# A change to a kernel

A Trainium2 kernel in raw Bass. Each change is traced through the code before it is run; then its result is given, and at the end why.

## The inputs

The reference program's inputs, by name, type and shape:

~~~text
x: float32 [64, 128, 128]
ctx_512: float32 [64, 120, 64]
L0_xattn_Wq: float32 [128, 128]
L0_xattn_Wkv: float32 [256, 64]
L0_xattn_Wo: float32 [128, 128]
L0_ffn_Wr: float32 [8, 128]
L0_ffn_br: float32 [8]
L0_ffn_W1: float32 [8, 512, 128]
L0_ffn_b1: float32 [8, 512]
L0_ffn_W2: float32 [8, 128, 512]
L0_ffn_b2: float32 [8, 128]
L1_xattn_ln1_g: float32 [128]
L1_xattn_ln1_b: float32 [128]
L1_xattn_ln2_g: float32 [128]
L1_xattn_ln2_b: float32 [128]
L1_xattn_a1_wq: float32 [16, 128, 32]
L1_xattn_a1_wk: float32 [16, 128, 32]
L1_xattn_a1_wv: float32 [16, 128, 32]
L1_xattn_a1_li1_w: float32 [512, 128]
L1_xattn_a1_li1_b: float32 [128]
L1_xattn_a1_lnx_g: float32 [128]
L1_xattn_a1_lnx_b: float32 [128]
L1_xattn_a1_lny_g: float32 [128]
L1_xattn_a1_lny_b: float32 [128]
L1_xattn_a1_ln3_g: float32 [128]
L1_xattn_a1_ln3_b: float32 [128]
L1_xattn_a1_li2_w: float32 [128, 512]
L1_xattn_a1_li2_b: float32 [512]
L1_xattn_a1_li3_w: float32 [512, 128]
L1_xattn_a1_li3_b: float32 [128]
L1_xattn_a2_wq: float32 [16, 128, 32]
L1_xattn_a2_wk: float32 [16, 64, 32]
L1_xattn_a2_wv: float32 [16, 64, 32]
L1_xattn_a2_li1_w: float32 [512, 128]
L1_xattn_a2_li1_b: float32 [128]
L1_xattn_a2_lnx_g: float32 [128]
L1_xattn_a2_lnx_b: float32 [128]
L1_xattn_a2_lny_g: float32 [64]
L1_xattn_a2_lny_b: float32 [64]
L1_xattn_a2_ln3_g: float32 [128]
L1_xattn_a2_ln3_b: float32 [128]
L1_xattn_a2_li2_w: float32 [128, 512]
L1_xattn_a2_li2_b: float32 [512]
L1_xattn_a2_li3_w: float32 [512, 128]
L1_xattn_a2_li3_b: float32 [128]
L1_ffn_router_w: float32 [128, 64]
L1_ffn_w1: float32 [64, 128, 128]
L1_ffn_w2: float32 [64, 64, 128]
~~~

## The kernel

This version passes the check below. Parts that the changes do not touch are left out, as marked.

~~~python
import concourse.bass as bass
from concourse import mybir
from contextlib import ExitStack
F32 = mybir.dt.float32
BF16 = mybir.dt.bfloat16
I32 = mybir.dt.int32
U32 = mybir.dt.uint32
ALU = mybir.AluOpType
ACT = mybir.ActivationFunctionType
AX = mybir.AxisListType
P = 128
TOK = 128
CTX = 120
LAT = 64
HEADS = 16
NG = 4
D0 = 8
D1 = 32
E0, FF0 = 8, 512
E1, TOPK, CAP, I1 = 64, 4, 128, 64
SCALE = float(D1) ** -0.5
EPS = 1e-5
def positive(n):
    return not isinstance(n, int) or n > 0
class Unit:
    def __init__(self, base, i, per, r):
        self.base, self.i, self.per, self.r = base, i, per, r
    def count(self, each, k=0):
        return self.i * (self.per * each) + ((self.base + self.r) * each + k)
    def shift(self, d):
        return Unit(self.base, self.i, self.per, self.r + d)
def build_program(nc, t, out, NB=64):
    NTOK = NB * TOK
    TILES0 = NB + E0
# ... lines 35 to 44 left out
    y127_d = nc.dram_tensor("y127_d", (E1, P), F32).ap()
    ctx = ExitStack()
    with ctx:
        def sb(name, shape, dt=F32):
            return ctx.enter_context(nc.sbuf_tensor(name, shape, dt))
        def sem(name):
            return ctx.enter_context(nc.semaphore(name))
        xres = sb("xres", [P, NB, P])
# ... lines 53 to 61 stand in the diff
        cst_i = sb("cst_i", [P, CSTI_WIDTH], I32)
        ident = cst[:, 0:128]
        ones32 = cst[:, 128:160]
        iota64 = cst[:, 160:224]
        slot0 = cst[:, 224:232]
        kmask = cst[:, 232:236]
        neghalf = cst[:, 236:237]
        tilenum = cst[0:1, 238:238 + TILES0]
# ... lines 70 to 91 left out
        kbd = sb("kbd", [P, NG, 512])
        v_all = sb("vS", [P, 1024 + 32])
        vS = v_all[:, 0:1024].rearrange("p (a w) -> p a w", a=2)
        prob = sb("prob", [P, 2, 512])
        pT = sb("pT", [P, 2, 512])
# ... lines 97 to 103 left out
        cstat = sb("cstat", [CTX, NB, 2])
        crs = sb("crs", [CTX, NB])
        yT = sb("yT", [P, P])
        cT = yT[0:LAT, 0:CTX]
        denT = sb("denT", [P, 512])
        yb = sb("yb", [P, 2, P])
        tmp = sb("tmp", [P, P])
        xx = sb("xx", [P, P])
# ... lines 112 to 118 stand in the diff
        ssb = zeros
        xp = sb("xp", [P, 2, P])
        z3 = sb("z3", [P, P])
        z3T = sb("z3T", [P, P])
        xnS = sb("xnS", [P, 2, P])
        xnT = sb("xnT", [P, P])
        st_h, st_x, st_c, st_3, st_n = (sb(n, [P, 10]) for n in
                                        ("st_h", "st_x", "st_c", "st_3", "st_n"))
        lg = sb("lg", [P, E1])
# ... lines 128 to 150 left out
        RING = 8
        RC = 8
        ids = denT[:, 0:TILES0].bitcast(I32)
        xg = qT[:, :, :].rearrange("p a (b d) -> p (a b) d", d=P)
        yS = vS[:, :, :].rearrange("p a (b d) -> p (a b) d", d=P)
# ... lines 156 to 162 stand in the diff
        nt_i = sb("nt_i", [1, E0], I32)
        nt_f = sb("nt_f", [1, E0])
        ends = sb("ends", [1, E0])
        etile, stile, btile = (rS[0:1, at:at + TILES0] for at in (0, P, 2 * P))
        etile_i = sb("etile_i", [1, TILES0], I32)
        base_i = sb("base_i", [1, TILES0], I32)
# ... lines 169 to 177 stand in the diff
        nm_part = [nm.rearrange("p (g k) -> p g k", g=NG)[:, :, 4 * k:4 * k + 4] for k in range(3)]
        nm_up = nm.bitcast(BF16).rearrange("p (k o) -> p k o", o=2)[:, :, 1]
        nm_upper = [nm_up.rearrange("p (g k) -> p g k", g=NG)[:, :, 4 * k:4 * k + 4] for k in range(2)]
        nm3T = sb("nm3T", [P, P], BF16)
# ... lines 182 to 191 left out
        core = ctx.enter_context(nc.psum_tensor("core", [P, 4, 512], F32))
        bank = [core[:, i, :] for i in range(4)]
        bank += [ctx.enter_context(nc.psum_tensor(f"bank{i}", [P, 512], F32)) for i in range(4, 8)]
# ... lines 195 to 200 left out
        s_ffnw = sem("s_ffnw")
# ... lines 202 to 210 left out
        s_score, s_nm, s_nmt, s_nmT = sem("s_score"), sem("s_nm"), sem("s_nmt"), sem("s_nmT")
        s_scoreT, s_pexp, s_pmask = sem("s_scoreT"), sem("s_pexp"), sem("s_pmask")
        s_den, s_denT = sem("s_den"), sem("s_denT")
# ... lines 214 to 220 stand in the diff
        s_z, s_c = sem("s_z"), sem("s_c")
        s_ht = sem("s_ht")
        s_zT = sem("s_zT")
# ... lines 224 to 255 left out
        s_gt, s_gT = sem("s_gt"), sem("s_gT")
        s_hps, s_h = sem("s_hps"), sem("s_h")
        s_htr, s_hT = sem("s_htr"), sem("s_hT")
        s_yps, s_y = sem("s_yps"), sem("s_y")
# ... lines 260 to 320 left out
        def earlier(i, k, d):
            return not isinstance(i, int) or i * RING + k >= d
# ... lines 323 to 326 left out
        def _(sp):
# ... lines 328 to 335 left out
            sp.dma_start(ctx_sb[:, 0:FIRST, :], c_v[:, 0:FIRST, :]).then_inc(s_x[0], 16)
# ... lines 337 to 339 left out
            sp.dma_start(br0[:, :], t["br0"].partition_broadcast(P)).then_inc(s_load0, 16)
            def load_rest():
                sp.dma_start(xres[:, FIRST:NB, :], x_v[:, FIRST:NB, :]).then_inc(s_x[1], 16)
                sp.dma_start(ctx_sb[:, FIRST:NB, :], c_v[:, FIRST:NB, :]).then_inc(s_x[1], 16)
# ... lines 344 to 348 left out
            def load_vectors(a):
                for n, dst in (("li1b", li1b), ("li3b", li3b), ("g_ln", g_ln), ("b_ln", b_ln)):
                    sp.dma_start(dst[a][:, :], t[f"{n}{a}"].partition_broadcast(P)).then_inc(s_load, 16)
# ... lines 352 to 362 left out
            xs1_v = xs1_d.rearrange("(p e) c -> p e c", e=E1)
            def start_rows1(k):
                e = slice(8 * k, 8 * k + 8)
                sp.dma_start(xs1_v[:, e, 0:P], zeros[:, :].unsqueeze(1).to_broadcast([P, 8, P]))\
                    .then_inc(s_init1, 16)
            def start_pads1():
                sp.dma_start(xs1_v[:, :, P:P + 2],
                             padlist1[:, :].bitcast(F32).rearrange("p (e c) -> p e c", c=2)).then_inc(s_init1, 16)
# ... lines 371 to 381 stand in the diff
            def half_a(at):
                u = at(0)
                if u and u.batch == 0:
# ... lines 385 to 403 left out
            for e in range(E0):
                at = sp.value_load(filled_i[0:1, e:e + 1], min_val=0, max_val=E0 * REGION0)
                n = 9 if e == E0 - 1 else 1
                sp.dma_start(xs_d[bass.ds(at, n * P), :].rearrange("(p a) d -> p a d", a=n),
                             zeros[:, :].unsqueeze(1).to_broadcast([P, n, P])).then_inc(s_pad, 16)
# ... lines 409 to 411 left out
            sp.wait_ge(s_pad, 16 * E0)
            def tile_ids(i, k, more):
# ... lines 414 to 418 left out
                sp.dma_start(ids[:, j:j + 1], list0_d[bass.ds(at, P), :]).then_inc(s_ids[k], 16)
# ... lines 420 to 422 left out
                sp.dma_start(xg[:, k, :], xs_d[bass.ds(at, P), :]).then_inc(s_ids[k], 16)
            ring_rounds(sp, TILES0, tile_ids, lambda last: None)
            for k in range(RING):
                sp.wait_ge(s_ysc[k], 16 * (TILES0 // RING))
            sp.wait_ge(s_y, TILES0)
# ... lines 428 to 443 left out
            def load_rows1(j):
                if positive(n := j // RING):
                    sp.wait_ge(s_ysc[j % RING], 16 * (TILES0 // RING + n))
# ... lines 447 to 458 left out
            for k in range(RING):
                sp.wait_ge(s_yld[k], 16 * (E1 // RING))
            for q in range(2):
                sp.dma_start(y127[E1 * q:E1 * q + E1, :], y127_d).then_inc(s_y127d, 16)
            for k in range(RING):
                sp.wait_ge(s_ysc[k], 16 * ((TILES0 + E1) // RING))
# ... lines 465 to 488 left out
        def _(pe):
            mm, tr = nc.tensor.matmul, nc.tensor.transpose
# ... lines 491 to 543 left out
            def half_a(at):
# ... lines 545 to 547 left out
                if h:
                    pe.wait_ge(s_z, h.n(1, 1))
                    tr(m0[:, 0:P], zS[:, :], ident)
                    tr(m0[0:LAT, P:P + CTX], ctx_sb[:, h.batch, :], ident[0:CTX, 0:CTX]).then_inc(s_ht, 1)
# ... lines 552 to 561 left out
                if t3:
                    pe.wait_ge(s_xn, t3.n(1, 1))
                    tr(m0[:, 256:384], xnR[:, t3.batch % 4, :], ident).then_inc(s_xnt, 1)
# ... lines 565 to 570 left out
                if u:
# ... lines 572 to 575 left out
                    tr(obank[:, P:2 * P], nma[:, 16:P + 16], ident).then_inc(s_anmt, 1)
# ... lines 577 to 595 left out
            pe.wait_ge(s_ffnw, 288)
            def tokens_in(u, q):
                k, i = u.r % RING, u.i + u.r // RING
                if u.base:
                    pe.wait_ge(s_g[k], i * 16 + 16)
                else:
                    pe.wait_ge(s_ids[k], i * 32 + 32)
                if positive(n := u.count(1, -1)):
                    pe.wait_ge(s_gT, n)
                tr(bank[q][:, 0:P], xg1[:, k, 0:P] if u.base else xg[:, k, :], ident).then_inc(s_gt, 1)
            def expert(eng, i, k):
                return eng.value_load(etile_i[0:1, bass.ds(i * RING + k, 1)], min_val=0,
# ... lines 608 to 617 stand in the diff
            def tile0(i, k, more):
                u = Unit(0, i, RING, k)
                q = k % 2
# ... lines 621 to 629 stand in the diff
                    out0(u.shift(-2), q, expert(pe, i, k - 2))
                if i * RING + k + 2 < TILES0:
                    tokens_in(u.shift(2), q)
            def end0(last):
                for k in (RING - 2, RING - 1):
                    out0(Unit(0, last, RING, k), k % 2, expert(pe, last, k))
            for k in range(2):
                tokens_in(Unit(0, 0, RING, k), k)
            ring_rounds(pe, TILES0, tile0, end0)
# ... lines 639 to 689 left out
            def half_b(at):
# ... lines 691 to 704 left out
                if t4 and t4.a:
                    pe.wait_ge(s_xn, t4.gb(1, 1))
                    tr(m0[:, 256:384], xnS[:, t4.bs, :], ident).then_inc(s_xnt, 1)
# ... lines 708 to 727 left out
                if u:
                    pe.wait_ge(s_nm, u.l(1, 1))
                    mm(m0[:, 0:P], nm_up, identb[:, :], start=True, stop=True).then_inc(s_nmt, 1)
# ... lines 731 to 734 left out
                if t2:
# ... lines 736 to 738 left out
                    tr(m0[:, 384:512], z3[:, :], ident).then_inc(s_z3t, 1)
# ... lines 740 to 765 left out
                if h:
                    pe.wait_ge(s_k, h.n(1, 1))
                    mm(dbank[0:h.T, :], y[:, :], wv[h.a][0:h.rk, :], start=True, stop=True)\
# ... lines 769 to 771 left out
            def glu_t(u, q):
                pe.wait_ge(s_h, u.count(1, 1))
                pe.wait_ge(s_hT, u.count(1, -1))
                pe.nop(nofuse=True)
                tr(bank[4 + q][:, 0:P], glu[:, q, :], ident).then_inc(s_htr, 1)
            def over_t(u, j):
                pe.wait_ge(s_hT, u.count(1, -1))
                if positive(j):
                    pe.wait_ge(s_poT, j)
                tr(bank[4][:, P:2 * P], pover[:, 2 * j:2 * j + 2, :].rearrange("p b e -> p (b e)"), ident)\
                    .then_inc(s_pot, 1)
            def out1(u, q, i, k):
                pe.wait_ge(s_hT, u.count(1, 1))
                pe.wait_ge(s_y, u.count(1, -1))
                if positive(n := Unit(0, u.i, RING, u.r).count(1, -1)):
                    pe.wait_ge(s_yl, n)
                mm(bank[6 + q][:, 0:P], h0T[:, q, 0:P],
                   w2_1[:, bass.ds(i * (RING // 2) + k // 2, 1), :].rearrange("p o h -> p (o h)"),
                   start=True, stop=True).then_inc(s_yps, 1)
            def tile1(i, k, more):
                u = Unit(TILES0, i, RING, k)
                q = k % 2
                pe.wait_ge(s_gT, u.count(1, 1))
                pe.wait_ge(s_h, u.count(1, -1))
# ... lines 796 to 815 stand in the diff
                u = Unit(0, i, RC, k)
                q, b = k % 2, i * RC + k
                if positive(n := u.count(1, -1)):
                    pe.wait_ge(s_acc, n)
                rows = slice(E1 * q, E1 * q + E1)
                mm(bank[2 + q][:, 0:P], pover[rows, b - q:b - q + 2, :].rearrange("p b e -> p (b e)"),
# ... lines 822 to 825 left out
        def _(act):
            af = nc.scalar.activation
            act.wait_ge(s_x[0], 32)
            def half_a(at):
                u, t, t3, h = at(0), at(-1), at(-3), at(1)
                if h:
                    act.wait_ge(s_ht, h.n(1, 1))
                    af(cT[:, :], m0[0:LAT, P:P + CTX], ACT.Copy)
                    af(zT[:, :], m0[:, 0:P], ACT.Copy).then_inc(s_zT, 1)
                    act.wait_ge(s_qps, h.n(1, 1))
                    for q in range(2):
                        last = af(qT[:, h.slot, q * P:(q + 1) * P], m1[:, 0:P], ACT.Identity,
                                  bias=zeros[:, 0:1], scale=qmask[:, q:q + 1])
                    last.then_inc(s_q, 1)
                if t3:
                    act.wait_ge(s_xnt, t3.n(1, 1))
                    af(xnT[:, :], m0[:, 256:384], ACT.Copy).then_inc(s_xnT, 1)
                if h:
                    for j in range(4):
                        last = af(kT2[:, h.slot, j * CTX:(j + 1) * CTX], m1[:, P:P + CTX], ACT.Identity,
                                  bias=kone[:, j:j + 1], scale=kmask[:, j:j + 1])
                    last.then_inc(s_k, 1)
                if u:
                    act.wait_ge(s_acols, u.n(1, 1))
                    for k in range(2):
                        dst = pTmb[k][0:CTX, :, :] if u.slot else pTb[0:CTX, 2 * k:2 * k + 2, :]
                        af(dst, core[0:CTX, 2 * k:2 * k + 2, :], ACT.Exp).then_inc(s_aexp, 1)
                if h:
                    if t:
                        act.wait_ge(s_aval, t.n(1, 1))
                    at_v = 512 * h.slot
                    af(v_all[0:CTX, at_v:at_v + 544].rearrange("p (g w) -> p g w", g=NG)[:, :, 0:P]
                       .rearrange("p g (j c) -> p g j c", j=4)[:, :, :, 0:D0],
# ... lines 859 to 877 stand in the diff
            act.wait_ge(s_ffnw, 288)
            weights0(0)
            weights0(1)
            ring_rounds(act, TILES0, tile0, lambda last: None)
            def inputs_b(h):
                act.wait_ge(s_ht, h.n(1, 1))
                if positive(n := h.l(1, 0)):
                    act.wait_ge(s_vps, n)
                if h.a:
                    af(cT[:, :], m0[0:LAT, P:P + CTX], ACT.Identity,
                       bias=cols[0:LAT, 1, 3:4], scale=cols[0:LAT, 1, 2:3])
# ... lines 889 to 892 left out
            def half_b(at):
                u, t2, t4, t5, h = at(0), at(-2), at(-4), at(-5), at(1)
                if t4 and t4.a:
# ... lines 896 to 898 left out
                    af(xnT[:, :], m0[:, 256:384], ACT.Copy).then_inc(s_xnT, 1)
                if h:
                    inputs_b(h)
                if u:
                    act.wait_ge(s_nmt, u.l(1, 1))
                    af(nm3T[:, :], m0[:, 0:P], ACT.Copy).then_inc(s_nmT, 1)
                if h:
                    act.wait_ge(s_kps, h.l(1, 1))
                    af(kT2[:, h.slot, 0:4 * h.T], dbank[:, 0:4 * h.T], ACT.Copy).then_inc(s_k, 1)
# ... lines 908 to 919 left out
                if h:
                    act.wait_ge(s_qps, h.n(1, 1))
                    af(qT[:, h.slot, :], obank[:, :], ACT.Copy).then_inc(s_q, 1)
                if t5 and t5.a:
                    act.wait_ge(s_v8, t5.b(1, 1))
                    af(expl[:, :], lg[:, :], ACT.Exp, bias=nv0[:, :], accum_out=esum[:, :])
                    af(e4[:, :], v8[:, 0:TOPK], ACT.Exp, bias=nv0[:, :]).then_inc(s_el, 1)
                if h:
# ... lines 928 to 930 left out
                    af(vS[0:h.T, h.slot, :], dbank[0:h.T, :], ACT.Copy).then_inc(s_v, 1)
                if t2:
                    act.wait_ge(s_li2, t2.l(1, 1))
                    for c in range(4):
                        last = af(hT[:, c * P:(c + 1) * P], m1[:, c * P:(c + 1) * P], ACT.Gelu,
                                  bias=b2c[t2.a][:, c:c + 1])
                    last.then_inc(s_gelu, 1)
                if t5 and t5.a:
                    act.wait_ge(s_xn, t5.gb(1, 1))
                    if positive(n := t5.pair(64)):
                        act.wait_ge(s_sc1[t5.bs], n)
                    af(xpay[:, t5.bs, :, 0:P], xnS[:, t5.bs, :].unsqueeze(1).to_broadcast([P, TOPK, P]), ACT.Copy)\
                        .then_inc(s_xpay, 1)
            pipeline_b(act, half_b)
            def silu_part(u, q):
# ... lines 946 to 962 stand in the diff
            ring_rounds(act, E1, tile1, end1)
        @block.gpsimd
        def _(pool):
            g_ = nc.gpsimd
            def rstd(st, added, n, rows=P, a=1.0, c=EPS):
                g_.tensor_scalar(st[0:rows, 8:9], st[0:rows, 7:8], a, c, ALU.mult, ALU.add).then_inc(added, 1)
                pool.wait_ge(added, n)
                pool.nop(nofuse=True)
                return g_.tensor_tensor(st[0:rows, 9:10], st[0:rows, 8:9], neghalf[0:rows, :], ALU.pow)
# ... lines 972 to 975 left out
            def half_a(at):
                t2, t5, h2 = at(-2), at(-5), at(2)
                if h2:
                    pool.wait_ge(s_hvar, h2.n(1, 1))
                    pool.nop(nofuse=True)
                    rstd(st_h, s_hadd, h2.n(1, 1)).then_inc(s_hrstd, 1)
# ... lines 982 to 992 left out
                if t2:
# ... lines 994 to 1001 left out
                    if positive(n := t2.n(1, -1)):
                        pool.wait_ge(s_xnt, n)
                        pool.nop(nofuse=True)
                    normalise(xnR[:, t2.batch % 4, :], xres[:, t2.batch, :], st_n).then_inc(s_xn, 1)
            pipeline_a(pool, half_a)
            def scatter(u, k, dst, at, src):
                pool.wait_ge(s_y, u.count(1, 1))
                pool.nop(nofuse=True)
                g_.indirect_dma_start(out=dst, out_offset=bass.IndirectOffsetOnAxis(
# ... lines 1011 to 1030 stand in the diff
            pool.wait_ge(s_init1, 16 * 9)
            def mask_pair(u, k):
                pool.wait_ge(s_pexp, u.l(2, k + 1))
                pool.nop(nofuse=True)
                if k == 0 and positive(n := u.l(1, 0)):
                    pool.wait_ge(s_val, n)
                    pool.nop(nofuse=True)
                g_.affine_select(out=pTmb[k][:, :, :].rearrange("p g (c s) -> p (g c) s", c=4),
# ... lines 1039 to 1050 left out
            def half_b(at):
                u, t, t2, t3, t6, t7, t8, h2 = (at(0), at(-1), at(-2), at(-3), at(-6), at(-7),
                                                at(-8), at(2))
                if t2:
                    g_.tensor_tensor(ssa[:, :], xxb[:, t2.ring, :], xo[:, :], ALU.add).then_inc(s_ssa, 1)
                    pool.wait_ge(s_ssa, t2.l(1, 1))
                    pool.nop(nofuse=True)
                    if t2.a:
                        g_.tensor_tensor(ssb[:, :], ssa[:, :], xres[:, t2.batch, :], ALU.add).then_inc(s_ssb, 1)
# ... lines 1060 to 1069 left out
                if h2:
                    pool.wait_ge(s_hvar, h2.n(1, 1))
                    pool.nop(nofuse=True)
                    if h2.a:
                        rstd(st_h, s_hadd, h2.n(1, 1)).then_inc(s_hrstd, 1)
                    else:
                        rstd(st_h, s_hadd, h2.n(1, 1), a=1.0 + EPS, c=EPS * EPS).then_inc(s_hrstd, 1)
# ... lines 1077 to 1084 left out
                if h2:
                    pool.wait_ge(s_xvar, h2.l(1, 1))
                    pool.nop(nofuse=True)
                    rstd(st_x, s_xadd, h2.l(1, 1)).then_inc(s_xrstd, 1)
# ... lines 1089 to 1092 left out
                    normalise(zS[:, :], xx[:, :], st_x).then_inc(s_z, 1)
# ... lines 1094 to 1098 left out
                if t:
                    pool.wait_ge(s_3var, t.l(1, 1))
                    pool.nop(nofuse=True)
                    rstd(st_3, s_3add, t.l(1, 1)).then_inc(s_3rstd, 1)
# ... lines 1103 to 1105 left out
            def step_c(i, k):
# ... lines 1107 to 1112 left out
                g_.tensor_tensor(csum2[:, k % 2, 0:256], cb[k][:, 0:256], cb[k][:, 256:512],
                                 ALU.add).then_inc(s_cs, 1)
# ... lines 1115 to 1117 left out
        def _(dve):
            v_ = nc.vector
            def after():
                dve.drain()
            def copy(o, i):
                return v_.tensor_copy(o, i)
# ... lines 1124 to 1155 left out
            def dest_a(v):
# ... lines 1157 to 1167 left out
                v_.tensor_reduce(dest[:, s, 0:1], posw[:, 0:E0], AX.X, ALU.max).then_inc(s_dest, 1)
# ... lines 1169 to 1191 left out
            def half_a(at):
# ... lines 1193 to 1201 left out
                if h2:
# ... lines 1203 to 1205 left out
                    normalise(zS[:, :], xres[:, h2.batch, :], st_h).then_inc(s_z, 1)
# ... lines 1207 to 1221 left out
                if t3:
# ... lines 1223 to 1225 left out
                    v_.tensor_tensor(lg[:, 0:E0], dbank[:, 0:E0], br0[:, :], ALU.add).then_inc(s_lg, 1)
# ... lines 1227 to 1230 left out
            copy(filled_i[:, :], count0[0:1, :]).then_inc(s_filled, 1)
# ... lines 1232 to 1248 left out
            after()
            v_.tensor_tensor(btile[:, :], tilenum, stile[:, :], ALU.subtract)
            after()
            v_.tensor_scalar(stile[:, :], etile[:, :], float(REGION0), None, ALU.mult)
            after()
            v_.scalar_tensor_tensor(base_i[:, :], btile[:, :], float(P), stile[:, :], ALU.mult, ALU.add)
            copy(etile_i[:, :], etile[:, :]).then_inc(s_map, 1)
            dve.wait_ge(s_load, 16 * N_LOADS)
# ... lines 1257 to 1321 stand in the diff
            def first_rows(h):
                s, b = h.bs, h.batch
                dve.wait_ge(s_y0[s], h.pair(16) + 16)
                v_.tensor_tensor(xres[:, b, :], xres[:, b, :], yb[:, s, :], ALU.add).then_inc(s_x2, 1)
            def first_stats(h):
                if h.a == 0:
                    dve.wait_ge(s_x2, h.b(1, 1))
                    v_.bn_stats(st_h[:, 0:6], xres[:, h.batch, :]).then_inc(s_ln, 1)
                else:
                    v_.bn_stats(st_h[:, 0:6], xp[:, h.bs, :]).then_inc(s_ln, 1)
            def first_mean(h):
                dve.wait_ge(s_ln, h.l(4, 1))
                v_.bn_aggr(st_h[:, 6:8], st_h[:, 0:6]).then_inc(s_hvar, 1)
            def centre(h):
                src = xp[:, h.bs, :] if h.a else xres[:, h.batch, :]
                dve.wait_ge(s_hvar, h.n(1, 1))
                v_.scalar_tensor_tensor(tmp[:, :], src, st_h[:, 6:7], g_ln[h.a][:, :],
                                        ALU.subtract, ALU.mult).then_inc(s_ln, 1)
            def second_rows(h):
# ... lines 1341 to 1344 left out
                v_.scalar_tensor_tensor(xx[:, :], tmp[:, :], st_h[:, 9:10], b_ln[h.a][:, :],
                                        ALU.mult, ALU.add).then_inc(s_ln, 1)
            def second_stats(h):
                dve.wait_ge(s_ln, h.l(4, 3))
                v_.bn_stats(st_x[:, 0:6], xx[:, :]).then_inc(s_ln, 1)
            def second_mean(h):
                dve.wait_ge(s_ln, h.l(4, 4))
                v_.bn_aggr(st_x[:, 6:8], st_x[:, 0:6]).then_inc(s_xvar, 1)
# ... lines 1353 to 1360 left out
            def spread_reciprocals(t):
                dve.wait_ge(s_spread, t.l(2, 1))
                v_.transpose(out=rS[:, :].rearrange("p (h x) -> p h x", x=D1),
                             in_=rd[:, :].unsqueeze(2).to_broadcast([P, HEADS, D1])).then_inc(s_spread, 1)
            def attended(t):
                dve.wait_ge(s_spread, t.l(2, 2))
                dve.wait_ge(s_val, t.l(1, 1))
                v_.tensor_tensor(oT[:, t.slot, :], obank[:, :], rS[:, :], ALU.mult).then_inc(s_oTb, 1)
# ... lines 1369 to 1372 left out
            def top_index(v):
# ... lines 1374 to 1376 left out
                v_.tensor_scalar(nv0[:, :], v8[:, 0:1], -1.0, None, ALU.mult).then_inc(s_v8, 1)
# ... lines 1378 to 1386 left out
            def positions(v):
                v_.tensor_tensor(pos[:, :], m1[:, 256:256 + E1], count1[:, :], ALU.add).then_inc(s_place, 1)
# ... lines 1389 to 1393 left out
            def overflow(v):
                v_.scalar_tensor_tensor(over[:, :], pos[:, :], float(CAP), mask_b[:, :],
                                        ALU.is_ge, ALU.mult).then_inc(s_pos, 1)
                dve.wait_ge(s_el, v.b(1, 1))
                v_.reciprocal(rsum[:, :], esum[:, :]).then_inc(s_place, 1)
            def slots(v):
                s = v.bs
                dve.wait_ge(s_pos, v.b(1, 1))
                v_.tensor_tensor(oh4s[:, :, :], oh4[:, :, :],
                                 posw[:, :].unsqueeze(1).to_broadcast([P, TOPK, E1]), ALU.mult).then_inc(s_place, 1)
# ... lines 1404 to 1426 left out
            def half_b(at):
# ... lines 1428 to 1440 left out
                if t2:
                    dve.wait_ge(s_3rstd, t2.l(1, 1))
                    normalise(z3[:, :], xo[:, :], st_3).then_inc(s_z3, 1)
# ... lines 1444 to 1451 left out
                if t3:
# ... lines 1453 to 1455 left out
                    v_.tensor_tensor(dst, m1[:, 0:P], ss[:, t3.slot, :], ALU.add).then_inc(s_sum, 1)
                if t4:
                    copy(lg[:, :], m1[:, 128:192]).then_inc(s_lg, 1)
# ... lines 1459 to 1466 left out
                if t3 and t3.a:
                    dve.wait_ge(s_sum, t3.l(1, 1))
                    v_.bn_stats(st_n[:, 0:6], xres[:, t3.batch, :]).then_inc(s_n6, 1)
# ... lines 1470 to 1473 left out
                if t3 and t3.a:
                    dve.wait_ge(s_n6, t3.b(1, 1))
                    v_.bn_aggr(st_n[:, 6:8], st_n[:, 0:6]).then_inc(s_nvar, 1)
# ... lines 1477 to 1500 left out
                if t3 and t3.a:
# ... lines 1502 to 1504 left out
                    v_.scalar_tensor_tensor(xnS[:, t3.bs, :], xres[:, t3.batch, :], st_n[:, 6:7],
                                            st_n[:, 9:10].to_broadcast([P, P]),
                                            ALU.subtract, ALU.mult).then_inc(s_xn, 1)
                if t:
# ... lines 1509 to 1515 left out
                    v_.bn_stats(st_3[:, 0:6], xo[:, :])
                    after()
                    v_.bn_aggr(st_3[:, 6:8], st_3[:, 0:6]).then_inc(s_3var, 1)
            pipeline_b(dve, half_b)
            def gate(u, q):
                dve.wait_ge(s_sil, Unit(0, u.i, RING, u.r).count(1, 1))
                if positive(n := Unit(0, u.i, RING, u.r).count(1, -1)):
# ... lines 1523 to 1532 stand in the diff
                    .then_inc(s_poT, 1)
            def result1(i, k, d):
                u, k = Unit(TILES0, i, RING, k - d), (k - d) % RING
                dve.wait_ge(s_yps, u.count(1, 1))
                dve.wait_ge(s_ysc[k], slot_uses(i, u.r, 0) * 16 + 16 * (TILES0 // RING))
                dve.nop(nofuse=True)
                v_.tensor_scalar(yS1[:, k, :], bank[6 + k % 2][:, 0:P], xg1[:, k, P + 1:P + 2], None,
# ... lines 1540 to 1561 stand in the diff
                q = k % 2
                dve.wait_ge(s_ov, u.count(1, 1))
                v_.tensor_tensor(acc[:, k, :],
                                 xres[:, bass.ds(i * RC + k, 1), :].rearrange("p o d -> p (o d)"),
                                 bank[2 + q][:, 0:P], ALU.add).then_inc(s_acc, 1)
                dve.wait_ge(s_cs, u.count(1, 1))
                v_.tensor_tensor(acc2[:, k, :], csum2[:, q, 0:P], csum2[:, q, P:2 * P], ALU.add)
                after()
# ... lines 1570 to 1604 left out
def layouts(np, a):
    c = np.ascontiguousarray
    o = {"x": a["x"], "ctx": a["ctx_512"]}
    NB = a["x"].shape[0]
# ... lines 1609 to 1639 left out
def kernel(**inputs):
# ... lines 1641 to 1645 left out
    NB = a["x"].shape[0]
# ... lines 1647 to 1653 left out
~~~

## The check

Each version is built for the chip and then run in the instruction-level simulator with its race detector on. The run must end, and the outputs must be finite and agree with the reference within bounds. A version can fail by a data race, a semaphore race, a deadlock, NaN or inf, wrong values, a read of memory that it has not written, or a refusal by the build. The simulator fills memory that was never written with NaN and refuses most reads of bytes that still belong to an earlier tile.

## Change 1, to the kernel above

~~~diff
--- before.py
+++ after.py
@@ -53,9 +53,10 @@
         ctx_sb = sb("ctx_sb", [CTX, NB, LAT])
         pover = sb("pover", [P, NB, E1])
         big = sb("big", [P, 12288])
-        w1T0 = big[:, 0:4096].rearrange("p (e f) -> p e f", e=E0)
-        w2T0 = big[:, 4096:8192].rearrange("p (e c d) -> p e c d", e=E0, c=4)
-        b1T0 = big[:, 8192:8192 + 4 * E0].rearrange("p (e c) -> p e c", e=E0)
+        W1X = 512 + 4 + P
+        w1x0 = big[:, 0:E0 * W1X].rearrange("p (e f) -> p e f", e=E0)
+        w2T0 = big[:, E0 * W1X:E0 * W1X + 4096].rearrange("p (e c d) -> p e c d", e=E0, c=4)
+        w1S = big[:, 9248:9248 + 4 * W1X].rearrange("p (a f) -> p a f", a=4)
         w1_1 = big[:, 0:8192].rearrange("p (e f) -> p e f", e=E1)
         w2_1 = big[:, 8192:12288].rearrange("p (e h) -> p e h", e=E1 // 2)
         cst = sb("cst", [P, CST_WIDTH - 512])
@@ -112,7 +113,6 @@
         shared = sb("shared", [P, 1024])
         xxb = shared[:, 0:512].rearrange("p (u d) -> p u d", d=P)
         hT = shared[:, 512:1024]
-        b2bc0 = shared[:, :].rearrange("p (e d) -> p e d", e=E0)
         xo = sb("xo", [P, P])
         ss = sb("ss", [P, 2, P])
         ssa = woT0
@@ -156,7 +156,8 @@
         xgT = pTm[:, 0, :].rearrange("p (b d) -> p b d", d=P)[:, 0:2, :]
         silu = pTm[:, 1, :].rearrange("p (b d) -> p b d", d=P)[:, 0:2, :]
         glu = pTm[:, 1, :].rearrange("p (b d) -> p b d", d=P)[:, 2:4, :]
-        h0, h0T = prob, pT
+        h0T = pT
+        hidT = [pT[:, 0, :], pT[:, 1, :], prob[:, 0, :], prob[:, 1, :]]
         ylast = oT[:, :, :].rearrange("p a (b d) -> p (a b) d", d=P)
         mp = oT[0:1, :, :].rearrange("p a b -> p (a b)")[:, 0:TILES0 * 7].rearrange("p (j e) -> p j e", e=7)
         mp2 = prob[0:1, :, :].rearrange("p a b -> p (a b)")[:, 0:TILES0 * 7].rearrange("p (j e) -> p j e", e=7)
@@ -169,9 +170,8 @@
         filled_i = sb("filled_i", [1, E0], I32)
         kT2 = pTm
         pTb = kbd
-        w1S = kbd[:, 0:2, :]
         pTmb = (prob, pT)
-        xnR = big[:, 8704:8704 + 4 * P].rearrange("p (u d) -> p u d", d=P)
+        xnR = big[:, 11776:11776 + 4 * P].rearrange("p (u d) -> p u d", d=P)
         nm = rdx[:, 0:P]
         nma = rdx[:, 0:P + 16]
         nmT = rdx[:, P:2 * P]
@@ -214,7 +214,7 @@
         s_val, s_oTb = sem("s_val"), sem("s_oTb")
         s_hvar, s_hrstd = sem("s_hvar"), sem("s_hrstd")
         s_xvar, s_xrstd = sem("s_xvar"), sem("s_xrstd")
-        s_cvar, s_crstd = sem("s_cvar"), sem("s_crstd")
+        s_csix, s_cvar, s_crstd = sem("s_csix"), sem("s_cvar"), sem("s_crstd")
         s_hadd, s_nadd, s_cadd = sem("s_hadd"), sem("s_nadd"), sem("s_cadd")
         s_xadd, s_3add = sem("s_xadd"), sem("s_3add")
         s_ssa, s_ssb = sem("s_ssa"), sem("s_ssb")
@@ -371,11 +371,11 @@
             def load_experts0(k):
                 if k < 8:
                     e = slice(k, k + 1)
-                    sp.dma_start(w1T0[:, e, :], t["w1T0"][:, e, :]).then_inc(s_ffnw, 16)
+                    sp.dma_start(w1x0[:, e, 0:512], t["w1T0"][:, e, :]).then_inc(s_ffnw, 16)
                     sp.dma_start(w2T0[:, e, :, :], t["w2T0"][:, e, :, :]).then_inc(s_ffnw, 16)
                 else:
-                    sp.dma_start(b1T0, t["b10"]).then_inc(s_ffnw, 16)
-                    sp.dma_start(b2bc0, t["b20"].partition_broadcast(P)).then_inc(s_ffnw, 16)
+                    sp.dma_start(w1x0[:, :, 512:516], t["b10"]).then_inc(s_ffnw, 16)
+                    sp.dma_start(w1x0[:, :, 516:W1X], t["b20"].partition_broadcast(P)).then_inc(s_ffnw, 16)
             c_rows = c_d.rearrange("(n p a) d -> n p a d", p=P, a=4)
             zeros4 = zeros[:, :].unsqueeze(1).to_broadcast([P, 4, P])
             n_c = CROWS // (4 * P)
@@ -608,10 +608,11 @@
                                       max_val=E0 - 1)
             def out0(u, q, e):
                 pe.wait_ge(s_hT, u.count(1, 1))
+                pe.wait_ge(s_h, u.count(1, 1))
                 if positive(n := u.count(1, -1)):
                     pe.wait_ge(s_y, n)
                 for c in range(4):
-                    last = mm(bank[6 + q][:, 0:P], h0T[:, q, c * P:(c + 1) * P],
+                    last = mm(bank[6 + q][:, 0:P], hidT[u.r % 4][:, c * P:(c + 1) * P],
                               w2T0[:, bass.ds(e, 1), c, :].rearrange("p o d -> p (o d)"),
                               start=(c == 0), stop=(c == 3))
                 last.then_inc(s_yps, 1)
@@ -621,9 +622,10 @@
                 pe.wait_ge(s_gT, u.count(1, 1))
                 if positive(n := u.count(1, -1)):
                     pe.wait_ge(s_h, n)
+                    pe.wait_ge(s_hT, n)
                 pe.wait_ge(s_wS, u.count(1, 1))
                 for c in range(4):
-                    last = mm(bank[2 + q][:, c * P:(c + 1) * P], w1S[:, q, c * P:(c + 1) * P],
+                    last = mm(bank[2 + q][:, c * P:(c + 1) * P], w1S[:, k % 4, c * P:(c + 1) * P],
                               xgT[:, q, :], start=True, stop=True)
                 last.then_inc(s_hps, 1)
                 if earlier(i, k, 2):
@@ -796,20 +798,21 @@
                 mm(bank[2 + q][:, 0:P], xgT[:, q, :],
                    w1_1[:, bass.ds(i * RING + k, 1), :].rearrange("p o f -> p (o f)"),
                    start=True, stop=True).then_inc(s_hps, 1)
-                if earlier(i, k, 2):
-                    out1(u.shift(-2), q, i, k - 2)
+                if i * RING + k + 2 < E1:
+                    tokens_in(u.shift(2), q)
                 if earlier(i, k, 1):
                     if q == 1:
                         over_t(u.shift(-1), i * (RING // 2) + k // 2)
                     glu_t(u.shift(-1), 1 - q)
-                if more:
-                    tokens_in(u.shift(1), 1 - q)
+                if earlier(i, k, 2):
+                    out1(u.shift(-2), q, i, k - 2)
             def end1(last):
                 u = Unit(TILES0, last, RING, RING - 1)
+                glu_t(u, 1)
                 out1(u.shift(-1), 0, last, RING - 2)
-                glu_t(u, 1)
                 out1(u, 1, last, RING - 1)
-            tokens_in(Unit(TILES0, 0, RING, 0), 0)
+            for k in range(2):
+                tokens_in(Unit(TILES0, 0, RING, k), k)
             ring_rounds(pe, E1, tile1, end1)
             pe.wait_ge(s_y127d, 32)
             def step_c(i, k):
@@ -859,19 +862,22 @@
                        m1[0:CTX, 256:384].rearrange("p (g j d) -> p g j d", g=NG, j=4), ACT.Copy)\
                         .then_inc(s_v, 1)
             pipeline_a(act, half_a)
-            def relu(u, q):
-                act.wait_ge(s_h, u.count(1, 1))
-                if positive(n := u.count(1, -1)):
+            def hidden0(u, q):
+                act.wait_ge(s_hps, u.count(1, 1))
+                if positive(n := u.count(1, -3)):
                     act.wait_ge(s_yps, n)
-                af(h0T[:, q, :], h0[:, q, :], ACT.Relu).then_inc(s_hT, 1)
+                for c in range(1, 4):
+                    last = af(hidT[u.r % 4][:, c * P:(c + 1) * P], bank[2 + q][:, c * P:(c + 1) * P],
+                              ACT.Relu, bias=w1S[:, u.r % 4, 512 + c:513 + c])
+                last.then_inc(s_hT, 1)
             def weights0(j):
                 e = act.value_load(etile_i[0:1, bass.ds(j, 1)], min_val=0, max_val=E0 - 1)
-                if positive(j - 1):
-                    act.wait_ge(s_hps, j - 1)
-                af(w1S[:, j % 2, :], w1T0[:, bass.ds(e, 1), :].rearrange("p o f -> p (o f)"), ACT.Copy)\
+                if positive(j - 3):
+                    act.wait_ge(s_y, j - 3)
+                af(w1S[:, j % 4, :], w1x0[:, bass.ds(e, 1), :].rearrange("p o f -> p (o f)"), ACT.Copy)\
                     .then_inc(s_wS, 1)
             def tile0(i, k, more):
-                relu(Unit(0, i, RING, k), k % 2)
+                hidden0(Unit(0, i, RING, k), k % 2)
                 if i * RING + k + 2 < TILES0:
                     weights0(i * RING + k + 2)
             act.wait_ge(s_map, 1)
@@ -946,17 +952,24 @@
                 act.wait_ge(s_hps, u.count(1, 1))
                 act.wait_ge(s_h, u.count(1, -1))
                 af(silu[:, q, 0:I1], bank[2 + q][:, 0:I1], ACT.Silu).then_inc(s_sil, 1)
+            def gate_T(u, q):
+                act.wait_ge(s_htr, Unit(0, u.i, RING, u.r).count(1, 1))
+                act.wait_ge(s_yps, u.count(1, -1))
+                af(h0T[:, q, 0:P], bank[4 + q][:, 0:P], ACT.Copy).then_inc(s_hT, 1)
             def last_slot(u, k, q):
-                act.wait_ge(s_y, u.count(1, 1))
+                act.wait_ge(s_yps, u.count(1, 1))
                 af(ylast[96:128, k, :], bank[6 + q][96:128, 0:P], ACT.Copy).then_inc(s_yl, 1)
             def tile1(i, k, more):
                 u = Unit(TILES0, i, RING, k)
                 silu_part(u, k % 2)
+                if earlier(i, k, 1):
+                    gate_T(u.shift(-1), (k - 1) % 2)
                 if earlier(i, k, 2):
                     if positive(n := slot_uses(i, k, 2) * 16):
                         act.wait_ge(s_yld[(k - 2) % RING], n)
                     last_slot(u.shift(-2), (k - 2) % RING, k % 2)
             def end1(last):
+                gate_T(Unit(TILES0, last, RING, RING - 1), 1)
                 for k in (RING - 2, RING - 1):
                     act.wait_ge(s_yld[k], last * 16)
                     last_slot(Unit(TILES0, last, RING, k), k, k % 2)
@@ -1011,20 +1024,21 @@
                     ap=at.bitcast(U32), axis=0), in_=src[:, k, :], in_offset=None,
                     bounds_check=dst.shape[0] - 1, oob_is_err=False)\
                     .then_inc(s_ysc[k], 16)
-            def context_roots():
-                pool.wait_ge(s_cvar, 1)
+            def context_roots(g):
+                b = slice(8 * g, 8 * g + 8)
+                pool.wait_ge(s_cvar, g + 1)
                 pool.nop(nofuse=True)
-                g_.tensor_scalar(crs[:, :], cstat[:, :, 1], 1.0, EPS, ALU.mult, ALU.add).then_inc(s_cadd, 1)
-                pool.wait_ge(s_cadd, 1)
+                g_.tensor_scalar(crs[:, b], cstat[:, b, 1], 1.0, EPS, ALU.mult, ALU.add).then_inc(s_cadd, 1)
+                pool.wait_ge(s_cadd, g + 1)
                 pool.nop(nofuse=True)
-                g_.tensor_tensor(crs[:, :], crs[:, :], neghalf[0:CTX, :].to_broadcast([CTX, NB]), ALU.pow)\
+                g_.tensor_tensor(crs[:, b], crs[:, b], neghalf[0:CTX, :].to_broadcast([CTX, 8]), ALU.pow)\
                     .then_inc(s_crstd, 1)
             def ids_there(j):
                 pool.wait_ge(s_ids[j % RING], j // RING * 32 + 32)
             tile_rows = lambda j: ids[:, j:j + 1]
             for j in range(TILES0):
-                if j == NB // 2 + 4:
-                    context_roots()
+                if j < NB and j % 8 == 6:
+                    context_roots(j // 8)
                 ids_there(j)
                 scatter(Unit(0, 0, RING, j), j % RING, y0_d, tile_rows(j), yS)
             pool.wait_ge(s_c0, 16 * (CROWS // (4 * P)))
@@ -1257,65 +1271,57 @@
             for a in range(2):
                 v_.tensor_tensor(li3b[a][:, :], li3b[a][:, :], li1b[a][:, :], ALU.subtract)
             dve.wait_ge(s_ffnw, 288)
-            def expert(i, k):
-                return dve.value_load(etile_i[0:1, bass.ds(i * RING + k, 1)], min_val=0,
-                                      max_val=E0 - 1)
             def tokens_T(u, q):
                 dve.wait_ge(s_gt, u.count(1, 1))
                 if positive(n := u.count(1, -1)):
                     dve.wait_ge(s_hps, n)
                 copy(xgT[:, q, :], bank[q][:, 0:P]).then_inc(s_gT, 1)
-            def hidden0(u, q, e):
+            def hidden0(u, q):
                 dve.wait_ge(s_hps, u.count(1, 1))
-                if positive(n := u.count(1, -1)):
-                    dve.wait_ge(s_hT, n)
-                v_.tensor_tensor(h0[:, q, :].rearrange("p (c t) -> p c t", c=4),
-                                 bank[2 + q][:, :].rearrange("p (c t) -> p c t", c=4),
-                                 b1T0[:, bass.ds(e, 1), :].rearrange("p o c -> p (o c)")
-                                 .unsqueeze(2).to_broadcast([P, 4, P]), ALU.add).then_inc(s_h, 1)
-            def result0(u, k, e):
+                if positive(n := u.count(1, -3)):
+                    dve.wait_ge(s_yps, n)
+                v_.tensor_scalar(hidT[u.r % 4][:, 0:P], bank[2 + q][:, 0:P],
+                                 w1S[:, u.r % 4, 512:513], 0.0, ALU.add, ALU.max).then_inc(s_h, 1)
+            def result0(u, k):
                 dve.wait_ge(s_yps, u.count(1, 1))
-                v_.tensor_tensor(yS[:, k, :], bank[6 + k % 2][:, 0:P],
-                                 b2bc0[:, bass.ds(e, 1), :].rearrange("p o d -> p (o d)"), ALU.add)\
+                v_.tensor_tensor(yS[:, k, :], bank[6 + k % 2][:, 0:P], w1S[:, k % 4, 516:W1X], ALU.add)\
                     .then_inc(s_y, 1)
+            six = (st_c, st_x, st_3, st_h)
+            def context_six(b):
+                v_.bn_stats(six[b % 4][0:CTX, 0:6], ctx_sb[:, b, :]).then_inc(s_csix, 1)
             def context_stats(b):
-                six = (st_c, st_x) if b % 4 else (st_3, st_h)
-                for k in range(2):
-                    v_.bn_stats(six[k][0:CTX, 0:6], ctx_sb[:, b + k, :])
-                after()
-                for k in range(2):
-                    last = v_.bn_aggr(cstat[:, b + k, :], six[k][0:CTX, 0:6])
-                if b == NB - 2:
+                dve.wait_ge(s_csix, b + 1)
+                last = v_.bn_aggr(cstat[:, b, :], six[b % 4][0:CTX, 0:6])
+                if b % 8 == 7:
                     last.then_inc(s_cvar, 1)
             def context_rows(b):
-                if b == 0:
-                    dve.wait_ge(s_crstd, 1)
-                for k in range(2):
-                    last = v_.tensor_scalar(ctx_sb[:, b + k, :], ctx_sb[:, b + k, :], cstat[:, b + k, 0:1],
-                                            crs[:, b + k:b + k + 1], ALU.subtract, ALU.mult)
-                if b == NB - 2:
+                if b % 8 == 0:
+                    dve.wait_ge(s_crstd, b // 8 + 1)
+                last = v_.tensor_scalar(ctx_sb[:, b, :], ctx_sb[:, b, :], cstat[:, b, 0:1],
+                                        crs[:, b:b + 1], ALU.subtract, ALU.mult)
+                if b == NB - 1:
                     last.then_inc(s_c, 1)
-            chosen = [None] * RING
             def tile0(i, k, more):
                 u = Unit(0, i, RING, k)
-                chosen[k] = expert(i, k)
-                hidden0(u, k % 2, chosen[k])
+                j = i * RING + k
+                if j < NB:
+                    context_six(j)
+                hidden0(u, k % 2)
+                if j < NB:
+                    context_stats(j)
                 if earlier(i, k, 2):
                     if positive(n := slot_uses(i, k, 2) * 16):
                         dve.wait_ge(s_ysc[(k - 2) % RING], n)
                         dve.nop(nofuse=True)
-                    result0(u.shift(-2), (k - 2) % RING, chosen[(k - 2) % RING])
-                j = i * RING + k
+                    result0(u.shift(-2), (k - 2) % RING)
                 if j + 2 < TILES0:
                     tokens_T(u.shift(2), k % 2)
-                if j < NB // 2:
-                    context_stats(2 * j)
-                elif j >= TILES0 - NB // 2:
-                    context_rows(2 * (j - TILES0 + NB // 2))
+                if j >= TILES0 - NB:
+                    context_rows(j - TILES0 + NB)
             def end0(last):
                 for k in (RING - 2, RING - 1):
                     dve.wait_ge(s_ysc[k], last * 16)
-                    result0(Unit(0, last, RING, k), k, chosen[k])
+                    result0(Unit(0, last, RING, k), k)
             for k in range(2):
                 tokens_T(Unit(0, 0, RING, k), k)
             ring_rounds(dve, TILES0, tile0, end0)
@@ -1523,10 +1529,6 @@
                     dve.wait_ge(s_htr, n)
                 v_.tensor_tensor(glu[:, q, q * I1:(q + 1) * I1], bank[2 + q][:, I1:2 * I1], silu[:, q, 0:I1],
                                  ALU.mult).then_inc(s_h, 1)
-            def gate_T(u, q):
-                dve.wait_ge(s_htr, Unit(0, u.i, RING, u.r).count(1, 1))
-                dve.wait_ge(s_yps, u.count(1, -1))
-                copy(h0T[:, q, 0:P], bank[4 + q][:, 0:P]).then_inc(s_hT, 1)
             def over_T(j):
                 dve.wait_ge(s_pot, j + 1)
                 copy(pover[:, 2 * j:2 * j + 2, :].rearrange("p b e -> p (b e)"), bank[4][:, P:2 * P])\
@@ -1540,22 +1542,20 @@
                                  ALU.mult).then_inc(s_y, 1)
             def tile1(i, k, more):
                 u = Unit(TILES0, i, RING, k)
+                if i * RING + k + 2 < E1:
+                    tokens_T(u.shift(2), k % 2)
                 gate(u, k % 2)
                 if earlier(i, k, 2):
                     result1(i, k, 2)
-                if earlier(i, k, 1):
-                    gate_T(u.shift(-1), (k - 1) % 2)
-                if more:
-                    tokens_T(u.shift(1), 1 - k % 2)
                 if k % 2 == 1:
                     over_T(i * (RING // 2) + k // 2)
             def end1(last):
                 result1(last, RING - 1, 1)
-                gate_T(Unit(TILES0, last, RING, RING - 1), 1)
                 result1(last, RING - 1, 0)
             for q in range(2):
                 v_.memset(glu[:, q, (1 - q) * I1:(2 - q) * I1], 0.0)
-            tokens_T(Unit(TILES0, 0, RING, 0), 0)
+            for k in range(2):
+                tokens_T(Unit(TILES0, 0, RING, k), k)
             ring_rounds(dve, E1, tile1, end1)
             def step_c(i, k):
                 u = Unit(0, i, RC, k)
~~~

### Trace

1. The diff, hunk by hunk.
   - `big` is re-cut into `w1x0`, `w2T0` and a four-slot `w1S`; `b2bc0` goes.
   - `hidT` names four slots in `pT` and `prob`.
   - `xnR` moves to 11776; `w1S` leaves `kbd`.
   - `s_csix` is added.
   - Expert loads go into `w1x0`.
   - PE `out0`/`tile0` gain waits on `s_h` and `s_hT`.
   - PE `tile1`/`end1` are reordered, with tokens two tiles ahead.
   - ACT gets `hidden0` (banks 2, 3), and `weights0` waits on `s_y`.
   - ACT takes `gate_T` (banks 4, 5), and `last_slot` waits on `s_yps`.
   - Pool `context_roots(g)` runs per 8 batches.
   - DVE `hidden0`, `result0` and the context steps are rewritten.
   - DVE loses `gate_T`, and its `tile1` is reordered.

2. Does the layout of `big` overlap? `W1X` = 512+4+128 = 644, so `w1x0` is 0:5152, `w2T0` is 5152:9248, `w1S` is 9248:11824 and `xnR` is 11776:12288. `w1S` slot 3 (11180:11824) shares 48 columns with `xnR` slot 0. Slot 3 is first written by `weights0(3)`, after ACT's `hidden0` of tile 1 has waited for `s_hps` 2. PE issues that matmul after all its `xnR` transposes, and PE matmuls complete in order. The overlap is in time-disjoint phases. `xnR` is clear of the expert DMAs ending at 9248.

3. Loads: 8 trips of 2 DMAs plus 2 make 18, times 16 = 288, which matches `wait_ge(s_ffnw, 288)`. Destination `w1x0[:, :, 512:516]` is [128, 8, 4] and `516:W1X` is [128, 8, 128], as before. The second-phase weights reuse `big`; the printed `sp.wait_ge(s_y, TILES0)` covers the last `w1S` read in `result0`. Lines 428 to 443 are left out.

4. Ring of `w1S`. `weights0(4)` overwrites tile 0's slot and waits `s_y` 1, given by `result0(0)`, its last reader. `weights0(71)` waits for 68, so tile 67 is done. PE, ACT and DVE read slot `k % 4`, and RING 8 is a multiple of 4. The ACT bias is ordered by `s_wS` to PE to `s_hps`. No reader is overtaken.

5. Ring of `hidT`. Tile 4 writes slot 0 after `s_yps` 1, and tile 71 after 68. ACT writes columns 128:512 and DVE 0:128; `out0` waits for both `s_hT` and `s_h`. The reuse of banks 2 and 3 waits for both readers. `prob` held `mp2`, and ACT waits for `s_map` first. DVE's `tensor_scalar` with one pointer scalar and one immediate is legal.

6. ACT and DVE `hidden0` both start from the same `s_hps` and read `bank[2 + q]` on all partitions, with nothing between them. The Trainium skill's PSUM page says that any two engines on one bank and quadrant collide, reads against reads included. Whether the simulator reports read against read is not shown, so this place stays open as a real chip hazard.

7. Context steps: can pool and DVE deadlock? Pool at j = 6 waits `s_cvar` 1, given by DVE in iteration 7 before `result0(5)`. Hmm-free check of the preceding pool work: scatter 5 needs `s_y` 6, from `result0(5)` in iteration 7. DVE then waits `s_crstd` 1 only in iteration 8. For g = 7, pool at 62 waits for iteration 63 and DVE waits for 8 at j = 64. `context_six(b)` is guarded by `s_csix` b+1. `cstat` and `crs` slices of different groups are disjoint. The cycle does not form.

8. PE `tile1`, tokens ahead: `tokens_in(u+2)` writes `bank[q]` after `s_gT` has counted tile u. `tokens_T(u+2)` overwrites `xgT[q]` after `s_hps` has counted tile u. At the start, tiles 0 and 1 wait for `s_gT` 71 and 72. At the end, tile 61 fetches 63. These counts fit.

9. ACT `gate_T` for tile n waits for `s_yps` 72+n-1, so `out1(n-2)` has released `h0T[q]`; for n = 0 that is 71, which covers tile 68, last in `hidT[0]`. PE `out1(n)` waits for `s_hT`, given one ACT iteration later than silu. `end1` runs `glu_t(63)`, `out1(62)`, `out1(63)`, and ACT supplies both counts. No cycle appears.

10. Bank 4 holds two things: `glu_t` of even tiles writes columns 0:128, and `over_t` writes 128:256. On PE at odd k the order is `over_t`, `glu_t(u.shift(-1), 1 - q)`, then `out1`. DVE reads the upper half in `over_T`, after `dve.wait_ge(s_pot, j + 1)`. Does anything keep that read away from the following transpose's write into the same bank? Before the change DVE ran `gate_T` first, which waited for `s_htr` of that same transpose. That wait moved to ACT.

11. Middle trip, tile 9: DVE `result1` for tile 7 waits for `s_yps` of tile 7, which PE issues after `glu_t(8)`. PE completes in order, so the transpose is finished before `over_T(4)`. The last odd trip, 63, is covered by `result1(61)` alike.

12. First odd trip, tile 1: `earlier(0, 1, 2)` is false, so there is no `out1` and no `result1`. DVE runs `tokens_T(3)`, whose `s_gt` comes from before `over_t` on PE. It runs `gate(1)`, where the count for `s_htr` is 1-1 = 0 and the wait is skipped. Then `over_T(0)` waits only for `s_pot` 1. PE goes from `over_t` straight to `glu_t(0)`, which waits for `s_h` 73 (from `gate(0)`) and `s_hT` 71, both independent of `over_T(0)`. PE writes `bank[4][:, 0:128]` while DVE may read `bank[4][:, 128:256]`, on all four quadrants. Disjoint columns do not help: the PSUM page guards by bank and quadrant.

13. Does the kernel treat this as a conflict elsewhere? `over_t` waits for `s_hT`, which protects only the read of bank 4's other half, so the passing code orders by bank. The same bank also has ACT's `gate_T` read unordered with DVE's `over_T`, and `last_slot` no longer waits for DVE's read of banks 6 and 7.

14. Ranking: the unordered PE write against the DVE read in bank 4 holds by the dependency graph on every schedule. The read-read pairs in banks 2 and 3 would be met even earlier if the detector counts them. Both are the same class. Counts, layouts and values otherwise fit, so the forecast is a PSUM bank conflict reported as a data race.

Verdict before the run: it fails with a data race (chance of passing: 24 in 100).

### Result

The version failed with a data race.

~~~text
PsumBankConflict: PSUM bank conflict (core 0): Activation READ(core) and the earlier DVE READ(core) both use PSUM bank 2, partitions 0-31, and nothing orders them: the earlier instruction is DVE instruction #1440 and engine Activation is only synchronized with DVE instructions through #1437.
Prior Instruction I-50231 : DVE TensorScalarPtr wait:S[s_hps]>=1 out=[dt.float32@pT_set:[[1024, 128], [1, 128]]] in=[dt.float32@core_set+1024:[[2048, 128], [1, 128]], dt.float32@big_set+9760:[[12288, 128], [1, 1]], 0] op0=AluOpType.add reverse0=False op1=AluOpType.max reverse1=False apply_transpose=False is_tensor_scalar_addr=False is_scalar_tensor_tensor=False is_tensor_tensor_scan=False negate_second_output=False  update:S[s_h]++1
Current Instruction I-31691 : ACT Activation wait:S[s_hps]>=1 out=[dt.float32@pT_set+128:[[1024, 128], [1, 128]]] in=[dt.float32@core_set+1152:[[2048, 128], [1, 128]], dt.float32@big_set+9761:[[12288, 128], [1, 1]], 1, 0] func=ActivationFunctionType.Relu 
~~~

## Trying a fix

Step 6 found it: the DVE read I-50231 (#1440) and ACT read I-31691 share bank 2 after `s_hps` 1; ACT is ordered only through #1437. ACT must wait for `s_h`. Bank 4 (steps 10, 12, 13) needs `s_hT` before `over_T`; banks 6, 7 need `s_y` in `last_slot`.

~~~diff
--- before.py
+++ after.py
@@ -865,4 +865,5 @@
             def hidden0(u, q):
                 act.wait_ge(s_hps, u.count(1, 1))
+                act.wait_ge(s_h, u.count(1, 1))
                 if positive(n := u.count(1, -3)):
                     act.wait_ge(s_yps, n)
@@ -958,5 +959,5 @@
                 af(h0T[:, q, 0:P], bank[4 + q][:, 0:P], ACT.Copy).then_inc(s_hT, 1)
             def last_slot(u, k, q):
-                act.wait_ge(s_yps, u.count(1, 1))
+                act.wait_ge(s_y, u.count(1, 1))
                 af(ylast[96:128, k, :], bank[6 + q][96:128, 0:P], ACT.Copy).then_inc(s_yl, 1)
             def tile1(i, k, more):
@@ -1549,4 +1550,5 @@
                     result1(i, k, 2)
                 if k % 2 == 1:
+                    dve.wait_ge(s_hT, u.count(1, 0))
                     over_T(i * (RING // 2) + k // 2)
             def end1(last):
~~~

ACT reads banks 2 and 3 after DVE's `s_h`. At odd tile n, `over_T` waits for `gate_T` of n-1, which follows PE's transpose; `s_poT` guards the next `over_t`. `last_slot` follows `result1`. The new waits add no cycle: `glu_t(n-1)` waits for `gate(n-1)` and an earlier `gate_T`, the `over_t` ahead of it on PE for an earlier `over_T`, and `result1` precedes `over_T`. The left-out lines, among them the second-phase loads into `big`, remain the main risk. Chance of passing: 80 in 100.

The patched version passed the check.

The run confirms that the patched version passes the check; it was not run on a chip. The patch cures the bank 2 and 3 fault: ACT's reads in `hidden0` now follow DVE's. It gives up the overlap of those two reads and keeps the split of the work. The waits before `over_T` and in `last_slot` were not tested alone, so neither is proven necessary by the run. The printed lines show no further place to mend.

## Why change 1 failed

The deciding rule is on the Trainium skill's PSUM page: two engines on one bank and quadrant at once collide, reads against reads and disjoint columns included. The check applies it to any two such accesses that nothing orders. A shared wait on the producer releases both readers together and orders neither after the other.

Before the change DVE alone read `bank[2 + q]` in the `tile0` phase, and ACT's `relu` read the SBUF copy `h0` after `s_h`.

A chip would be harmed too whenever the two reads overlap in time (not run). With streams of accesses made to overlap, the page measured ScalarE-read with VectorE-read raising `PSUM_COLLISION` on 20 of 20 executes, with readers mostly getting wrong data.

The trace in hindsight. The verdict was right. Its leading cause was not the reported one: step 14 ranked first "the unordered PE write against the DVE read in bank 4", while the message names DVE and ACT reads of bank 2. Step 6 had found that pair but left it open because "Whether the simulator reports read against read is not shown"; the result settles that it does. Step 14's conditional "met even earlier" was right.

The second faults of steps 12 and 13 were not reached by the failing run. The patched version orders them: `over_T` waits for `s_hT` of the tile before, which follows both PE's transpose and ACT's `gate_T` read of bank 4, and `last_slot` waits for `s_y` again. Step 3 left lines 428 to 443 open, and they stay unseen.

To carry over. When two engines access PSUM, for instance because an evacuation is split between ScalarE and VectorE or moved from one to the other, check that each pair of accesses, reads included, uses different banks or quadrants or is ordered; disjoint columns and a shared wait on the producer do not suffice.
